# A change to a kernel

A Trainium2 kernel in raw Bass. Each change is traced through the code before it is run; then its result is given, and at the end why.

## The inputs

The reference program's inputs, by name, type and shape:

~~~text
L0_attn_u: float32 [2, 2048, 512]
L0_attn_W_in: float32 [1160, 512]
L0_attn_conv_w: float32 [640, 1, 4]
L0_attn_conv_b: float32 [640]
L0_attn_W_out: float32 [512, 512]
L0_attn_A_log: float32 [8]
L0_attn_D_param: float32 [8]
L0_attn_dt_bias: float32 [8]
L0_ffn_W_up: float32 [2048, 512]
L0_ffn_W_gate: float32 [2048, 512]
L0_ffn_W_down: float32 [512, 2048]
~~~

## The kernel

This version passes the check below. Parts that the changes do not touch are left out, as marked.

~~~python
from contextlib import ExitStack
import concourse.bass as bass
from concourse import mybir
F32 = mybir.dt.float32
F16 = mybir.dt.float16
F8 = mybir.dt.float8e4
ALU = mybir.AluOpType
ACT = mybir.ActivationFunctionType
AX = mybir.AxisListType
P = 128
B, L, D, E = 2, 2048, 512, 2048
H, N, HD = 8, 64, 64
KD, KE = D // P, E // P
TG = 512
CH = TG // P
NG = B * L // TG
GB = NG // B
# ... lines 18 to 24 left out
HT, HE, HK = TG // 2, D // 2, KE // 2
AS = 2.0 ** 7
A_MIN = -200.0
def macaron_kernel(nc, u, w_up, w_gate, w_down, w_in, w_out, conv_w, conv_b, head_par, out):
    top = ExitStack()
# ... lines 30 to 33 left out
    def sem(ctx, name):
        return ctx.enter_context(nc.semaphore(name))
    def sems(ctx, name, n):
        return [sem(ctx, f"{name}{i}") for i in range(n)]
    with top:
        xa = sb(top, "xa", [P, 3, CH, D])
        spare = sb(top, "spare", [P, 20 * D])
        ws = spare[:, 0:4096].bitcast(F8).rearrange("p (s k e) -> p s k e", s=4, k=2)
# ... lines 42 to 47 stand in the diff
        xn = sb(top, "xn", [P, CH, D])
        xnt = sb(top, "xnt", [P, KD, TG])
        xtp = [xnt[:, a:a + KD // 2, :].rearrange("p k t -> p (k t)").bitcast(F16) for a in (0, KD // 2)]
        xhi, xlo = (v.rearrange("p (c k t) -> p k c t", c=CH, k=KD) for v in xtp)
        ident = sb(top, "ident", [P, P])
        neg_half = sb(top, "neg_half", [P, CH])
        silu_scale = sb(top, "silu_scale", [P, 1])
        hid_scale = sb(top, "hid_scale", [P, 1])
        tern_done = sem(top, "tern_done")
        out_scale = sb(top, "out_scale", [P, 1])
        late = sb(top, "late", [P, KD * E])
        late_in = sem(top, "late_in")
# ... lines 60 to 72 left out
        def after(n):
            return n + 1
        def start_counts(eng, counting, head_start=()):
            ahead = dict(head_start)
            for s in counting:
                eng.sem_inc(s, 1 + ahead.get(s, 0))
        out_v = out.rearrange("(t p) d -> p t d", p=P)
        out_p = out.rearrange("(g p c) d -> g p (c d)", p=P, c=CH)
        def by_tile(ap):
            return ap.rearrange("p (c t) -> p c t", c=CH)
        def ffn_part(tag, first):
            ctx = ExitStack()
            with ctx:
                h = sb(ctx, tag + "h", [P, 2, 4, HT])
                sums = [behind.rearrange("p (s t) -> p s t", s=4), spare[:, 7680:8704].rearrange("p (s t) -> p s t", s=4)]
                hhi = sb(ctx, tag + "hhi", [P, HK, 7, HT], F16)
                hlo = sb(ctx, tag + "hlo", [P, HK, 7, HT], F16)
                stat = sb(ctx, tag + "stat", [P, CH, 6])
# ... lines 91 to 96 left out
                tr_both = ps(ctx, tag + "tr_ps", [P, 2 * TG])
                tr_ps = [tr_both[:, TG * i:TG * (i + 1)] for i in range(2)]
                NC = 1
                A_ps, B_ps, C_ps, E_ps, G_ps = up_ps, gate_ps[0], gate_ps[1], tr_ps[0], tr_ps[1]
# ... lines 101 to 110 left out
                ug_done = sem(ctx, tag + "ug_done")
                sil_done = sem(ctx, tag + "sil_done")
                hid_done = sems(ctx, tag + "hid_done", 2)
# ... lines 114 to 117 left out
                down_done = sem(ctx, tag + "down_done")
# ... lines 119 to 122 left out
                x_out = rows_out if first else sem(ctx, tag + "x_out")
                p_done = sem(ctx, tag + "p_done")
# ... lines 125 to 133 left out
                if first:
# ... lines 135 to 137 left out
                    raw_d = [flat_lo[:, 5 * 7 * HT:5 * 7 * HT + 4096].bitcast(F32), xn[:, :, :].rearrange("p c d -> p (c d)"),
                             spare[:, 16 * D:20 * D], xa[:, 2, :, :].rearrange("p c d -> p (c d)")]
# ... lines 140 to 152 left out
                    tr_done = sem(ctx, "tr_done")
# ... lines 154 to 164 left out
                done_before = ()
                if first:
                    done_before += ((sum_step, 4 * HK),)
                else:
                    done_before += ((stat_done, CH), (mv_done, 1), (var_done, 1), (rstd_done, 1))
                u_p = u.rearrange("(g p c) d -> g p (c d)", p=P, c=CH)
                raws = [(w_up, 0), (w_gate, 1), (w_down, 2)]
                def slot(g):
                    return (g if first else g + 2) % 3
# ... lines 174 to 240 left out
                def product_at(g, name, p):
# ... lines 242 to 245 left out
                    elif p < HK - 1:
# ... lines 247 to 255 left out
                def pair_sums_start(eng, ops, g, p):
                    A11, A12, A21, A22, (S1, S2, S3, S4) = sum_parts(g, p)
                    for half in range(2):
                        eng.wait_ge(hid_done[half], after(HK * g + p + 1))
# ... lines 260 to 263 left out
                    elif p:
# ... lines 265 to 267 left out
                    ops.tensor_tensor(S1, A21, A22, ALU.add).then_inc(sum_step, 1)
# ... lines 269 to 279 left out
                with nc.Block() as block:
                    @block.sync
                    def _(sp):
                        def turn_sums(g):
                            sp.wait_ge(rh_done, after(6 * (g - NC) + 6))
                            sp.wait_ge(rl_done, after(2 * (g - NC) + 2))
                            if g > NC:
                                sp.wait_ge(p_done, product_at(g - 1, "P4", HK - 1))
                            sp.sem_inc(sp_free, 1)
                            for dst, src in zip(xst, rows[g % 2]):
                                sp.dma_start_transpose(dst.rearrange("p (n t) -> p n t", t=P),
                                                       src.rearrange("p c o d -> p (c o d)")).then_inc(st_turned, 16)
                        def of_group(g):
                            return xa[:, slot(g), :, :].rearrange("p c d -> p (c d)")
                        def load(g, src):
                            sp.dma_start(of_group(g), src[g]).then_inc(x_in, 16)
                        def load_next(g):
                            sp.dma_start(xa[:, slot(g), :, :], out_v[:, 0:CH, :]).then_inc(x_in, 16)
                        def store(g):
                            sp.wait_ge(res_done, res_at(g, STEPS[-1]))
                            if first or g:
                                sp.dma_start(out_p[g], of_group(g)).then_inc(x_out, 16)
                            else:
                                sp.dma_start(out_v[:, 0:CH, :], xa[:, slot(0), :, :]).then_inc(x_out, 16)
                        def store_last(g):
                            at = STEPS[ORDER.index("P6")]
                            sp.wait_ge(res_done, res_at(g, at - 2))
                            sp.dma_start(out_p[g][:, 0:2 * D], xa[:, slot(g), 0:2, :].rearrange("p c d -> p (c d)"))\
                              .then_inc(x_out, 16)
                            for column, n in ((1, at), (0, STEPS[-1])):
                                sp.wait_ge(res_done, res_at(g, n))
                                cols = slice(HE * column, HE * (column + 1))
                                sp.dma_start(out_p[g].rearrange("p (c d) -> p c d", c=CH)[:, 2:4, cols], xa[:, slot(g), 2:4, cols])\
                                  .then_inc(x_out, 16)
                        if first:
                            load(0, u_p)
                            for w in (0, 1, 2):
                                for q in range(4):
                                    if (w, q) == (2, 1):
                                        sp.wait_ge(tr_done, after(KD))
                                    for a, b in ((0, 1024), (1024, 2048)) if (w, q) == (0, 3) else ((0, 2048),):
                                        sp.dma_start(raw_q(w, q)[:, a:b], raws[w][0][:, q * 2048 + a:q * 2048 + b])\
                                          .then_inc(raw_in[4 * w + q if a == 0 else 12], 16)
                            sp.wait_ge(x_in, 16)
                            load(1, u_p)
                            sp.wait_ge(tern_done, N_TERN)
# ... lines 326 to 331 stand in the diff
                            if NC <= g + 1 < NG:
                                turn_sums(g + 1)
                            if first and g + 1 == NG - 1:
                                sp.wait_ge(st_turned, 32 * (NG - NC))
                                sp.wait_ge(t_done, 16)
                                for dst, src in late_loads:
                                    sp.dma_start(dst, src[:, :]).then_inc(late_in, 16)
                            if first or g < NG - 1:
# ... lines 340 to 342 left out
                            if g < NG - 1:
                                sp.wait_ge(x_out, 16 * (g + 1))
                            if g + 3 < NG:
                                load(g + 3, u_p if first else out_p)
                            elif first and g + 3 == NG:
                                load_next(NG)
                        if not first:
                            sp.wait_ge(x_out, 16 * (NG + 2))
                    @block.gpsimd
                    def _(pool):
                        start_counts(pool, [rstd_done, *hla_done, *hlo_done], done_before)
                        if first:
# ... lines 355 to 372 left out
                        def t_sums(a, b):
                            B11, B21, B22, T4, T1, T2, T3 = (wd[:, i, :, :] for i in range(7))
                            for n in range(a, b):
# ... lines 376 to 378 left out
                                if n == 12:
                                    pool.wait_ge(down_done, after(7))
# ... lines 381 to 383 left out
                        def s_sum(i):
# ... lines 385 to 392 left out
                            dst, a, b, op = ((S1, A21, A22, ALU.add), (S2, S1, A11, ALU.subtract),
# ... lines 394 to 436 left out
                        if first:
# ... lines 438 to 442 left out
                        with pool.Fori(NC + first, NG - 2) as g:
# ... lines 444 to 447 left out
                    def _(act):
# ... lines 449 to 458 left out
                        def high_part(k):
                            act.wait_ge(tr_done, after(k + 1))
# ... lines 461 to 474 left out
                        def copy_transposed(k):
                            act.wait_ge(tr_done, after(KD + k + 1))
                            nc.scalar.activation(xnt[:, k, :], tr_ps[k % 2][:, :], ACT.Copy).then_inc(xlo_done[k % 2], 1)
# ... lines 478 to 488 left out
                        def silu(g, i):
# ... lines 490 to 494 left out
                            else:
                                act.wait_ge(ug_done, after(KE * g + i + 1))
# ... lines 497 to 514 left out
                        def hid_high_direct(p):
                            if p == 6:
                                act.wait_ge(abs_done, 12)
                            for i in range(2):
                                act.wait_ge(hid_done[i], after(p + 1))
                            nc.scalar.activation(hhi[:, p, 0:4, :], h[:, p % 2, :, :], ACT.Copy).then_inc(hhi_done, 2)
                        def hid_high(g, p):
                            for half in range(2):
                                act.wait_ge(hid_done[half], after(HK * g + p + 1))
# ... lines 524 to 563 left out
                        def up_first(g, p):
                            act.wait_ge(p_done, product_at(g, "P2", p))
# ... lines 566 to 568 left out
                        def up_second(g, p):
                            act.wait_ge(p_done, product_at(g, "P3", p))
                            nc.scalar.activation(h[:, p % 2, 2:4, :], two(B_ps[:, :]), ACT.Silu,
                                                 scale=silu_scale[:, 0:1]).then_inc(sil_done, 1)
                        def copy_p1(g, p):
                            act.wait_ge(p_done, product_at(g, "P1", p))
                            if p == 0:
                                act.wait_ge(hid_done[0], after(HK * g))
                            act.wait_ge(sil_done, after(KE * g + 2 * p))
                            nc.scalar.activation(B_ps[:, :], A_ps[p % 2][:, :], ACT.Copy).then_inc(u1_done, 1)
                        def copy_u2(g, p):
                            act.wait_ge(p_done, product_at(g, "P6", p))
                            for half in range(2 if p == 0 else 1):
                                act.wait_ge(hid_done[half], after(HK * g + p))
                            nc.scalar.activation(C_ps[:, :], B_ps[:, :], ACT.Copy).then_inc(u2_done, 1)
                        def copy_p5(g, p):
                            act.wait_ge(p_done, product_at(g, "P5", p))
                            act.wait_ge(c22_done, after(pair_of(g, p)))
                            nc.scalar.activation(p5_sb, E_ps[:, :], ACT.Copy).then_inc(c5_done, 1)
                        def seven(g):
# ... lines 589 to 605 left out
                            if g + 2 < NG:
                                for c in range(2):
                                    rows_high(g + 2, c)
                            if first and g == NG - 1:
                                for k in range(KD):
                                    copy_transposed(k)
                        if first:
# ... lines 613 to 615 left out
                        for g in range(NC, NG):
                            seven(g)
                    @block.vector
                    def _(dve):
# ... lines 620 to 625 stand in the diff
                            nc.vector.bn_stats(stat[:, c, :], xa[:, slot(g), c, :]).then_inc(stat_done, 1)
                        def variance(g):
                            for c in range(CH):
                                last = nc.vector.bn_aggr(mv[:, c, :], stat[:, c, :])
                            last.then_inc(mv_done, 1)
                            dve.wait_ge(mv_done, after(g + 1))
                            nc.vector.tensor_scalar(var[:, :], mv[:, :, 1], LN_EPS, None, ALU.add)\
                              .then_inc(var_done, 1)
                        def normal(g, c, dst):
                            return nc.vector.tensor_scalar(dst, xa[:, slot(g), c, :], mv[:, c, 0:1],
# ... lines 636 to 641 left out
                        def rows_start(g, c):
# ... lines 643 to 647 left out
                            elif first:
                                dve.wait_ge(tern_done, N_TERN)
                            normal(g, c, tr_ps[0][:, :]).then_inc(ln_step, 1)
                            normal(g, c + 2, spare[:, 8704:9216]).then_inc(ln_step, 1)
                        def rows_sums(g, c):
                            n = 6 * (2 * (g - NC) + c)
                            B12, B22, T2, T4 = (tst[:, i, :] for i in range(4))
                            B11, B21, T1, T3 = (tr_ps[i][:, a:a + HE] for i in range(2) for a in (0, HE))
                            if first and n == 0:
# ... lines 657 to 664 left out
                        def rows_low(g, c):
                            hi, lo = (rows[g % 2][i][:, c, :, :] for i in range(2))
                            for n, (to, src, of) in enumerate(((lo[:, 2:4, :], two(tr_ps[1][:, :]), hi[:, 2:4, :]),
                                                               (lo[:, 0:2, :], two(tr_ps[0][:, :]), hi[:, 0:2, :]),
# ... lines 669 to 676 left out
                        def hidden(g, i):
                            dve.wait_ge(sil_done, after(KE * g + i + 1))
                            if first:
                                dve.wait_ge(ug_done, after(i + 1))
                            at = halves(i, i // 2 % 2)
                            nc.vector.scalar_tensor_tensor(at, at, hid_scale[:, 0:1], two(gate_ps[i % 2][:, :]),
                                                           ALU.mult, ALU.mult).then_inc(hid_done[i % 2], 1)
                        def add_product(g, name):
                            j = ORDER.index(name)
                            dve.wait_ge(down_done, down_at(g, name))
                            for n, (row, column) in enumerate(PRODUCT[name][2]):
                                if n == 0 and j:
                                    dve.wait_ge(res_done, res_at(g, STEPS[j - 1]))
                                dst = xa[:, slot(g), 2 * row:2 * row + 2, HE * column:HE * (column + 1)]
                                src = bank(name).rearrange("p (m d) -> p m d", m=2)
                                nc.vector.scalar_tensor_tensor(dst, src, out_scale[:, 0:1], dst, ALU.mult, ALU.add)\
# ... lines 693 to 695 left out
                        def add_products(g, ln):
                            for name in ORDER:
                                add_product(g, name)
                                if ln == NG and name == "P2":
                                    normalize(NG, xn)
                                elif ln is not None and ln < NG:
                                    for do, c in STEPS_OF.get(name, ()):
                                        do(ln, c)
                            if g == NG - 2:
# ... lines 705 to 741 left out
                        def add_tile(t):
                            done = (0, 1, 2, STEPS[2], STEPS[-1])
                            dve.wait_ge(down_done, down_tile(t))
# ... lines 745 to 747 left out
                            nc.vector.scalar_tensor_tensor(dst, down_ps[:, D * (t % 2):D * (t % 2 + 1)], out_scale[:, 0:1],
                                                           dst, ALU.mult, ALU.add).then_inc(res_done, done[t + 1] - done[t])
# ... lines 750 to 771 left out
                        def up_sum(g, p):
# ... lines 773 to 775 left out
                            nc.vector.tensor_tensor(B_ps[:, :], B_ps[:, :], p5_sb, ALU.add).then_inc(u4_done, 1)
                        def gate_sum(g, p):
                            dve.wait_ge(p_done, product_at(g, "P7", p))
                            nc.vector.tensor_tensor(G_ps[:, :], C_ps[:, :], p5_sb, ALU.add).then_inc(c22_done, 1)
                        def hidden_second(g, p):
# ... lines 781 to 783 left out
                            nc.vector.scalar_tensor_tensor(at, at, hid_scale[:, 0:1], two(G_ps[:, :]), ALU.mult, ALU.mult)\
                              .then_inc(hid_done[1], 1)
                        def hidden_first(g, p):
                            dve.wait_ge(p_done, product_at(g, "P4", p))
                            dve.wait_ge(sil_done, after(KE * g + 2 * p + 1))
                            at = h[:, p % 2, 0:2, :]
                            nc.vector.scalar_tensor_tensor(at, at, hid_scale[:, 0:1], two(C_ps[:, :]), ALU.mult, ALU.mult)\
                              .then_inc(hid_done[0], 1)
                        def seven(g):
                            ln = g + 2 if g + 2 < NG else NG if first and g == NG - 1 else None
# ... lines 794 to 807 left out
                        if first:
# ... lines 809 to 819 left out
                        def abs_half(w, q):
                            for n, (at, a, b) in enumerate({(0, 2): ((5, 1024, 2048),), (0, 3): ((6, 512, 1024), (7, 1536, 2048)),
                                                            (1, 3): ((4, 1024, 2048),)}[w, q]):
                                dve.wait_ge(raw_in[12 if n else 4 * w + q], 16)
                                nc.vector.tensor_reduce(wsum[:, w, at:at + 1], raw_q(w, q)[:, a:b], AX.X, ALU.add,
                                                        apply_absolute_value=True).then_inc(abs_half_done, 1)
                        def abs_whole(w, q):
                            dve.wait_ge(raw_in[4 * w + q], 16)
                            nc.vector.tensor_reduce(wsum[:, w, q:q + 1], raw_q(w, q), AX.X, ALU.add,
                                                    apply_absolute_value=True).then_inc(abs_half_done, 1)
                        def weight_scale(w):
                            dve.wait_ge(sum_done, w + 1)
                            step(nc.vector.tensor_reduce(total[:, w:w + 1], scale_bank(w), AX.X, ALU.add))
                            for dst, by in ((half, 0.5), (nhalf, -0.5)):
# ... lines 834 to 836 left out
                                nc.vector.tensor_scalar(dst[:, w:w + 1], total[:, w:w + 1], by / (D * E), by * Q_EPS,
                                                        ALU.mult, ALU.add).then_inc(sc_done, 1)
                            dve.wait_ge(sc_done, steps[0])
                        def whole_scale(w):
                            step(nc.vector.tensor_scalar(scale[:, w:w + 1], total[:, w:w + 1], 1.0 / (D * E), Q_EPS,
                                                         ALU.mult, ALU.add))
# ... lines 843 to 866 left out
                        if first:
# ... lines 868 to 891 left out
                                combine(n)
                            direct_group(last_weights)
                        else:
                            group(0)
                        for g in range(NC, NG):
# ... lines 897 to 904 stand in the diff
                                if n:
                                    pe.wait_ge(c5_done, after(pair_of(NG, 0)))
                                    pe.wait_ge(hid_done[1], after(HK * NG))
                            if n:
                                pe.wait_ge(xlo_done[k % 2], after(2 * n + k // 2))
                            to = tr_ps[k % 2] if n else first_tr(k)
                            for c in range(CH):
                                last = nc.tensor.transpose(to[:, c * P:(c + 1) * P],
# ... lines 913 to 921 stand in the diff
                            if acc is None:
                                acc = (up_ps, gate_ps)[which][i % 2][:, :]
                            if first:
                                pe.wait_ge(tern_done, 1 + max(n for n, (v, q, e0, e1) in enumerate(TERNARY)
                                                              if v == which and q == e // 4 and e0 <= e % 4 * P < e1))
# ... lines 927 to 932 left out
                        def product(g, name, m, p0=0, p1=HK):
# ... lines 934 to 948 left out
                            if first and m == 0 and p0 == 0:
# ... lines 950 to 958 left out
                            if m == 1 and p1 == HK:
                                last.then_inc(down_done, 1)
# ... lines 961 to 973 left out
                        def down_tile_of(t, p0, p1):
# ... lines 975 to 993 left out
                            if p1 == HK:
                                last.then_inc(down_done, 1 if t < CH - 1 else 7 - t)
                        def direct_group(between):
                            for i in range(5, KE):
                                pe.wait_ge(sil_done, after(i - 1))
                                up_or_gate(i, 0).then_inc(up_done, 1)
                                pe.wait_ge(hid_done[i % 2], after(i // 2))
                                up_or_gate(i, 1).then_inc(ug_done, 1)
# ... lines 1002 to 1025 left out
                        def p1(g, p):
# ... lines 1027 to 1031 left out
                            of_pair(p, "P1", A_ps[p % 2], True).then_inc(p_done, 1)
                        def p2(g, p):
                            pe.wait_ge(u1_done, after(pair_of(g, p) + 1))
                            of_pair(p, "P2", A_ps[p % 2], False).then_inc(p_done, 1)
                        def p5(g, p):
# ... lines 1037 to 1039 left out
                            of_pair(p, "P5", E_ps, True).then_inc(p_done, 1)
                        def p6(g, p):
                            pe.wait_ge(u1_done, after(pair_of(g, p) + 1))
                            of_pair(p, "P6", B_ps, False).then_inc(p_done, 1)
                        def p7(g, p):
                            pe.wait_ge(u2_done, after(pair_of(g, p) + 1))
                            of_pair(p, "P7", C_ps, False).then_inc(p_done, 1)
                        def p3(g, p):
                            pe.wait_ge(u4_done, after(pair_of(g, p) + 1))
                            of_pair(p, "P3", B_ps, False).then_inc(p_done, 1)
                        def p4(g, p):
                            pe.wait_ge(c22_done, after(pair_of(g, p) + 1))
                            of_pair(p, "P4", C_ps, False).then_inc(p_done, 1)
# ... lines 1053 to 1081 left out
                        if first:
# ... lines 1083 to 1110 left out
                            for i in range(5):
                                if i > 1:
                                    pe.wait_ge(hid_done[i % 2], after(i // 2))
                                up_or_gate(i, 1).then_inc(ug_done, 1)
# ... lines 1115 to 1122 left out
        def ssm_part():
            ctx = ExitStack()
            with ctx:
# ... lines 1126 to 1165 left out
                out_ps = ps(ctx, "s_out", [P, D])
                x_in = sem(ctx, "s_x_in")
                r_in = sem(ctx, "s_r_in")
# ... lines 1169 to 1174 left out
                tr_done = sem(ctx, "s_tr_done")
# ... lines 1176 to 1201 left out
                out_done = sem(ctx, "s_out_done")
# ... lines 1203 to 1221 left out
                done_before = ((stat_done, CH), (mv_done, 1), (var_done, 1), (rstd_done, 1), (xn_done, 1), (tr_done, KD),
# ... lines 1223 to 1226 left out
                FIRST, LAST, BEHIND = (0, 0), (GB - 1, 1), (GB, 0)
                def w_conv(f, i):
                    return ((W_BC, 7, 8, 9, 10) if f is LAST else (7, 9, 10, 12, 14) if f is FIRST else (W_BC, 7, 8, 10, 13))[i]
                def w_z(f, i):
                    return ((11, 13, 14, 15) if f is LAST else (8, 11, 13, 15) if f is FIRST else (9, 11, 14, 15))[i]
# ... lines 1232 to 1259 left out
                EVE = (GB - 1, 0)
                def final(g, c):
                    return (g is EVE or g is LAST) and c == CH - 1
                def all_groups(eng, group):
# ... lines 1264 to 1266 left out
                    group(EVE, LAST, None)
                    group(LAST, None, BEHIND)
                with nc.Block() as block:
                    @block.sync
                    def _(sp):
                        def move_c(f):
                            n = order(f)
                            sp.wait_ge(xc_done, after(NCONV * n + 1))
                            for dst in (cz[half(0), f[1], :], cc[half(0), f[1], :], cc[half(1), f[1], :]):
                                sp.dma_start(dst, xc[N:2 * N, f[1], 4, :]).then_inc(cc_in, 16)
                        def load(f):
                            sp.wait_ge(xn_done, after(order(f)))
                            sp.dma_start(xa[:, 2, :, :], out_v[:, bass.ds(tile(f, 0), CH), :]).then_inc(x_in, 16)
                        def load_chunk(f, c):
                            sp.dma_start(xa[:, 0, c, :], out_v[:, bass.ds(tile(f, c), 1), :]).then_inc(r_in, 16)
                        def store_chunk(g, c):
                            q = CH * order(g) + c
                            sp.wait_ge(res_done, after(q + 1))
                            sp.dma_start(out_v[:, bass.ds(tile(g, c), 1), :], xa[:, 0, c, :]).then_inc(chunks_out, 16)
                        start_counts(sp, [], done_before)
# ... lines 1287 to 1289 left out
                        sp.wait_ge(rows_out, 16 * NG)
                        sp.wait_ge(set_done, N_SET)
                        move_c(FIRST)
                        def group(g, front, ahead):
                            if g is EVE:
                                load(BEHIND)
                            elif g is not LAST:
# ... lines 1297 to 1303 stand in the diff
                                    load_chunk(front, c)
                        all_groups(sp, group)
                        sp.wait_ge(cc_in, 48 * NG)
                    @block.gpsimd
                    def _(pool):
                        start_counts(pool, [rstd_done, am_high_done, am_done, dx_done, dtxe_done, cd_done], done_before)
# ... lines 1310 to 1340 left out
                        def group(g, front, ahead):
                            b = g[1]
                            for c in range(CH):
# ... lines 1344 to 1357 left out
                                if g is LAST and 0 < c < CH - 1:
# ... lines 1359 to 1366 left out
                                if (g is not LAST or c == 0) and c < CH - 1:
                                    masked(g, c + 1)
                                elif front is not None:
# ... lines 1370 to 1377 left out
                    def _(act):
                        start_counts(act, [*wide_free, pad_done, xc_done, exp_done, lx_done, ecb_done], done_before)
                        def copy_transposed(f, k):
                            bank, _ = wide_use(f, W_TR[k])
                            act.wait_ge(tr_done, after(KD * order(f) + k + 1))
                            nc.scalar.activation(xnt[:, k, :], wide[bank][:, :], ACT.Copy).then_inc(wide_free[bank], 1)
                        def high_parts(k0, k1):
                            act.wait_ge(z_in, after(KD * order(LAST) + CH))
                            for k in range(k0, k1):
                                act.wait_ge(tr_done, after(KD * order(BEHIND) + k + 1))
# ... lines 1388 to 1405 left out
                        def gate(f, i):
                            bank, _ = wide_use(f, w_z(f, i))
                            act.wait_ge(z_in, after(KD * order(f) + i + 1))
                            if f is LAST:
# ... lines 1410 to 1413 left out
                        def copy_dta(f, g):
                            act.wait_ge(dta_in, after(order(f) + 1))
                            if f is FIRST:
                                nc.scalar.activation(zs[:, f[1], KD - 1, :], out_ps[:, :], ACT.Copy).then_inc(first_dta_done, 1)
# ... lines 1418 to 1490 left out
                    def _(dve):
# ... lines 1492 to 1494 left out
                        def stats(f, c0=0, c1=CH):
                            dve.wait_ge(x_in, 16 * order(f))
                            for c in range(c0, c1):
                                nc.vector.bn_stats(stat[:, c, :], xa[:, 2, c, :]).then_inc(stat_done, 1)
                        def variance(f):
# ... lines 1500 to 1503 left out
                            nc.vector.tensor_scalar(var[:, :], mv[:, :, 1], LN_EPS, None, ALU.add).then_inc(var_done, 1)
                        def normalize(f, c0=0, c1=CH):
                            dve.wait_ge(rstd_done, after(order(f) + 1))
                            dve.wait_ge(tr_done, after(KD * order(f)))
# ... lines 1508 to 1517 left out
                        def taps(f, i):
# ... lines 1519 to 1521 left out
                            for t in range(TAPS - 1):
                                if t:
                                    dve.wait_ge(tap_done, after((TAPS - 1) * n + t))
                                nc.vector.scalar_tensor_tensor(xc[:, b, blk, :], xpad[:, t:t + TG], cvw[:, blk, t:t + 1],
                                                               xc[:, b, blk, :], ALU.mult, ALU.add).then_inc(tap_done, 1)
                        def softplus_start(f):
# ... lines 1528 to 1530 left out
                            nc.vector.tensor_reduce(dtv[:, :].rearrange("p (c h) -> p c h", h=H),
                                                    src[:, :].rearrange("p (c s n) -> p c n s", c=CH, n=DTW)[:, :, 0:H, :],
                                                    AX.X, ALU.add).then_inc(free, 1)
# ... lines 1534 to 1543 left out
                        def softplus_end(f, part):
# ... lines 1545 to 1551 left out
                            if part == 0:
                                dve.wait_ge(exp_done, after(n + 1))
                                step(nc.vector.tensor_scalar(r, dtv[:, :], 0.0, None, ALU.max))
                                step(nc.vector.tensor_scalar(v, u, 2.0, None, ALU.add))
# ... lines 1556 to 1559 left out
                                for odd in (13, 11, 9):
                                    step(nc.vector.scalar_tensor_tensor(p, p, 1.0 / odd, s2, ALU.add, ALU.mult))
                                assert count[0] == SP_HALF
                                return
                            for odd in (7, 5, 3):
                                step(nc.vector.scalar_tensor_tensor(p, p, 1.0 / odd, s2, ALU.add, ALU.mult))
                            step(nc.vector.scalar_tensor_tensor(p, p, 1.0, s, ALU.add, ALU.mult))
                            d = dt[:, f[1], :, :].rearrange("p c h -> p (c h)")
                            step(nc.vector.scalar_tensor_tensor(d, p, 2.0, r, ALU.mult, ALU.add))
# ... lines 1569 to 1575 left out
                        def residual(g, c):
                            q = CH * order(g) + c
                            dve.wait_ge(out_done, after(q + 1))
                            dve.wait_ge(r_in, 16 * (q + 1))
                            nc.vector.tensor_tensor(xa[:, 0, c, :], xa[:, 0, c, :], out_ps[:, :], ALU.add)\
                              .then_inc(res_done, 1)
                        def group(g, front, ahead):
                            b = g[1]
                            for c in range(CH):
# ... lines 1585 to 1606 left out
                                elif g is LAST:
                                    residual(EVE, CH - 1)
                                if c == 0 and front is not None:
                                    taps(front, 0)
                                if c == 3 and front is LAST:
# ... lines 1612 to 1622 left out
                                dve.wait_ge(out_done, after(q))
                                nc.vector.tensor_tensor(yv[:, :, :], y_ps, dx[:, :, :], ALU.add).then_inc(y1_done, 1)
# ... lines 1625 to 1637 left out
                                if g is LAST:
                                    taken(dve, g, w_z(g, c))
                                elif c == 0:
# ... lines 1641 to 1644 left out
                                if c in (1, 2) and front is not None and front is not LAST:
                                    softplus_end(front, c - 1)
                                if not final(g, c):
                                    dve.wait_ge(st_done, after(q + 1))
                                    dve.wait_ge(s1_done, after(q + 1))
                                    nc.vector.tensor_tensor(state[b], state[b], st_ps, ALU.add).then_inc(s2_done, 1)
                                if c == 0 and ahead is not None:
                                    stats(ahead, 0, CH // 2)
                                if c == 0 and front is not None:
                                    softplus_start(front)
                                if front is not None:
# ... lines 1656 to 1662 stand in the diff
                        dve.wait_ge(a_exp_done, 1)
                        nc.vector.tensor_scalar(a_neg[:, :], a_exp[:, :], -1.0, None, ALU.mult).then_inc(a_neg_done, 1)
                        dve.wait_ge(a_neg_done, 1)
                        taps(FIRST, 0)
# ... lines 1667 to 1680 left out
                    def _(pe):
# ... lines 1682 to 1685 left out
                        def transposes(f, k0, k1):
                            if k0 == 0:
                                pe.wait_ge(xn_done, after(order(f) + 1))
                            for k in range(k0, k1):
                                if f is BEHIND and k > 1:
                                    pe.wait_ge(lx_done, after(CH * order(LAST) + CH))
# ... lines 1692 to 1696 left out
                                last.then_inc(tr_done, 1)
# ... lines 1698 to 1708 left out
                        def project_dta(f):
                            acc = out_ps if f is FIRST else product(f, W_DTA)
# ... lines 1711 to 1724 left out
                        def project_z(f, i, m0=0, m1=KD):
                            acc = product(f, w_z(f, i)) if m0 == 0 else wide[wide_use(f, w_z(f, i))[0]]
                            if f is LAST:
# ... lines 1728 to 1737 left out
                        def sum_decays(f):
                            pe.wait_ge(a_done, after(order(f) + 1))
                            acc = out_ps if f is FIRST else product(f, w_dec(f))
# ... lines 1741 to 1820 left out
                        def project_out(g, c, k0=0, k1=KD):
                            q = CH * order(g) + c
                            if k0 == 0:
                                pe.wait_ge(y4_done, after(q + 1))
                                pe.wait_ge(res_done, after(q))
                            for k in range(k0, k1):
# ... lines 1827 to 1833 stand in the diff
                                    transposes(front, 0, 2)
                                    chunk_decays(g, c, front)
                                else:
                                    chunk_decays(g, c)
                                chunk_start(g, c)
                                if c:
                                    project_out(g, c - 1)
                                elif g is LAST:
                                    project_out(EVE, CH - 1, KD // 2, KD - 1)
# ... lines 1843 to 1845 left out
                                if front is not None:
                                    if c == 0:
                                        project_dta(front)
                                    if c == 3 and front is not LAST:
                                        sum_decays(front)
                                    if c:
                                        project_conv(front, c + 1, 0, KD // 2 if front is LAST else KD)
                                if g is LAST and c > 1:
                                    project_z(g, c, KD // 2, KD)
                                elif g is LAST and c == 0:
                                    project_out(EVE, CH - 1, KD - 1, KD)
# ... lines 1857 to 1860 left out
                                if front is LAST and c:
# ... lines 1862 to 1865 left out
                                elif front is not None and c:
                                    project_z(front, c - 1)
                                if g is LAST and c < CH - 1:
                                    project_z(g, c + 1, 0, KD // 2 if c else KD)
                                elif g is LAST:
                                    transposes(BEHIND, 0, KD // 2)
                                chunk_state(g, c)
                            if g is LAST:
                                transposes(BEHIND, KD // 2, KD)
                            if front is not None and front is not LAST:
                                project_z(front, CH - 1)
                            if g is EVE:
# ... lines 1878 to 1882 left out
                        start_counts(pe, [tr_done, conv_in, dta_in, dt_in, z_in, dec_in, seg_done, cb_done, bc_done, xt_done, y_done, st_done,
                                          out_done], done_before)
# ... lines 1885 to 1890 left out
                        project_conv(FIRST, 3)
                        project_z(FIRST, 2)
                        pe.wait_ge(set_done, N_SET)
                        sum_decays(FIRST)
                        project_conv(FIRST, 4)
                        project_z(FIRST, 3)
                        all_groups(pe, group)
        ffn_part("f1_", True)
        ssm_part()
        ffn_part("f2_", False)
def kernel(L0_attn_u, L0_attn_W_in, L0_attn_conv_w, L0_attn_conv_b, L0_attn_W_out, L0_attn_A_log, L0_attn_D_param,
           L0_attn_dt_bias, L0_ffn_W_up, L0_ffn_W_gate, L0_ffn_W_down):
    import numpy as np
    import concourse.bacc as bacc
    from concourse.bass_utils import run_bass_kernel_spmd
    def rows(w_t, blocks):
        n = w_t.shape[1]
# ... lines 1908 to 1930 left out
~~~

## The check

Each version is built for the chip and then run in the instruction-level simulator with its race detector on. The run must end, and the outputs must be finite and agree with the reference within bounds. A version can fail by a data race, a semaphore race, a deadlock, NaN or inf, wrong values, a read of memory that it has not written, or a refusal by the build. The simulator fills memory that was never written with NaN and refuses most reads of bytes that still belong to an earlier tile.

## Change 1, to the kernel above

~~~diff
--- before.py
+++ after.py
@@ -42,6 +42,8 @@
         s_done = sem(top, "s_done")
         rows_out = sem(top, "rows_out")
         chunks_out = sem(top, "chunks_out")
+        edge_out = sem(top, "edge_out")
+        edge_done = sem(top, "edge_done")
         wu = sb(top, "wu", [P, KD, E], F8)
         wg = sb(top, "wg", [P, KD, E], F8)
         wd = sb(top, "wd", [P, 7, HK, HE], F8)
@@ -326,6 +328,8 @@
                             load(2, u_p)
                         else:
                             load(2, out_p)
+                            sp.wait_ge(edge_done, 1)
+                            sp.dma_start(out_v[:, CH * NG - 1:CH * NG, :], xa[:, 0, CH - 1, :]).then_inc(chunks_out, 16)
                             sp.wait_ge(chunks_out, 16 * CH * NG)
                             load(1, out_p)
                         for g in range(NG):
@@ -620,6 +624,10 @@
                         start_counts(dve, [*hid_done, stat_done, mv_done, var_done, res_done, u4_done,
                                            c22_done, ln_step, rl_done, sum_step]
                                      + ([*xlo_done, xn_done] if first else []), done_before)
+                        if not first:
+                            dve.wait_ge(edge_out, 1)
+                            nc.vector.tensor_tensor(xa[:, 0, CH - 1, :], xa[:, 0, CH - 1, :], tr_ps[1], ALU.add)\
+                              .then_inc(edge_done, 1)
                         def stats(g, c):
                             if c == 0:
                                 dve.wait_ge(x_in, 16 * (g + 1) if first else 16 * max(g, 2))
@@ -897,8 +905,8 @@
                             seven(g)
                     @block.tensor
                     def _(pe):
-                        start_counts(pe, [ug_done, down_done, p_done]
-                                     + ([tr_done] if first else []), done_before)
+                        if first:
+                            start_counts(pe, [ug_done, down_done, p_done, tr_done], done_before)
                         def transposes(n, k):
                             if k == 0:
                                 pe.wait_ge(xn_done, after(n + 1))
@@ -913,9 +921,12 @@
                                                            xn[:, c, k * P:(k + 1) * P], ident[:, :])
                             last.then_inc(tr_done, 1)
                         def up_gate(g, i):
-                            pe.wait_ge(hid_done[i % 2], after(HK * g + i // 2))
+                            if i > 1:
+                                pe.wait_ge(hid_done[i % 2], after(HK * g + i // 2))
                             pe.sem_inc(pe_free, 1)
                             up_or_gate(i, 0)
+                            if i == 0:
+                                start_counts(pe, [ug_done, down_done, p_done], done_before)
                             up_or_gate(i, 1).then_inc(ug_done, 1)
                         def up_or_gate(i, which, k0=0, k1=KD, acc=None):
                             e, w = block_of(i), (wu, wg)[which]
@@ -1297,7 +1308,7 @@
                                 load(ahead)
                             if front is not None:
                                 move_c(front)
-                            for c in range(CH):
+                            for c in range(CH - 1 if g is LAST else CH):
                                 store_chunk(g, c)
                                 if front is not None:
                                     sp.wait_ge(chunks_out, 16 * (CH * order(g) + c + 1))
@@ -1656,7 +1667,9 @@
                                     taps(front, c + 1)
                             if g is LAST:
                                 low_parts(0, KD)
-                            if g is not EVE:
+                            if g is LAST:
+                                dve.wait_ge(r_in, 16 * CH * NG)
+                            elif g is not EVE:
                                 residual(g, CH - 1)
                         f1 = (0, 1)
                         dve.wait_ge(late_in, 16 * N_LATE)
@@ -1827,7 +1840,7 @@
                                 last = nc.tensor.matmul(out_ps[:, :], yv[:, k, :], wout[:, k, :],
                                                         start=(k == 0), stop=(k == KD - 1))
                             if k1 == KD:
-                                last.then_inc(out_done, 1)
+                                last.then_inc(edge_out if g is LAST and c == CH - 1 else out_done, 1)
                         def group(g, front, ahead):
                             for c in range(CH):
                                 if front is not None and c == 0:
~~~

### Trace

1. The hunks in order.
- Hunk 1: two new top-level semaphores, `edge_out` and `edge_done`.
- Hunk 2: SP of `f2_` waits `edge_done` 1, then stores `xa[:, 0, 3, :]` to `out_v` tile 31 on `chunks_out`.
- Hunk 3: DVE of `f2_` waits `edge_out` 1, adds `tr_ps[1]` into `xa[:, 0, 3, :]`, increments `edge_done`.
- Hunk 4: PE `start_counts` at the head of the block only when `first`.
- Hunk 5: `up_gate` drops the `hid_done` wait for i = 0, 1, and seeds `ug_done`, `down_done`, `p_done` after the first up matmuls.
- Hunk 6: SSM SP stores only chunks 0..2 of LAST.
- Hunk 7: SSM DVE replaces `residual(LAST, 3)` by a wait on `r_in` 16·4·8 = 512.
- Hunk 8: the last output matmul of LAST chunk 3 increments `edge_out` instead of `out_done`.

2. Constants. CH = 4, NG = 2·2048/512 = 8, GB = 4, LAST = (3, 1), EVE = (3, 0). There are 32 chunks; LAST chunk 3 is q = 31 if order(LAST) = 7, which fits `rows_out` 16·NG and `cc_in` 48·NG.

3. `chunks_out` count. The SSM part now issues 31 stores, giving 496. The new store in `f2_` adds 16, giving 512. `sp.wait_ge(chunks_out, 16 * CH * NG)` needs 512, reached only when all 32 have landed. Inside the LAST group `front` is None, so the intermediate waits are not issued there. The count is met exactly.

4. `r_in` wait. `load_chunk` runs for every `front` inside the group loop; LAST's four chunks are loaded while g is EVE. The old `residual(LAST, 3)` waited `16 * (q + 1)` = 512, the same value as the new wait. So `xa[:, 0, 3, :]` has landed before DVE reaches the new add, which comes later on the same queue.

5. `out_done` now stops one short. The printed waits are `after(q)` before the `yv` add, highest q = 31, needing 31 increments, which `project_out` of chunks 0..30 supply; and `residual` for q ≤ 30, needing `after(q + 1)` ≤ after(31). `res_done` is waited by `project_out` at `after(q)` = after(31) and by `store_chunk` up to q = 30 at after(31); residuals 0..30 give that. No printed wait hangs.

6. Does `tr_ps[1]` of `f2_` hold the bytes of `out_ps`? The matmul writes `out_ps = ps(ctx, "s_out", [P, D])`, 512 fp32, one bank, allocated in the SSM context. The new read is `tr_ps[1] = tr_both[:, 512:1024]`, a different tensor named `f2_tr_ps`, allocated after the SSM context closed. The FFN part uses `up_ps` (A_ps indexed `p % 2`, two banks), `gate_ps` (two), `down_ps` (`D * (t % 2)`, two) and `tr_both`, written last of the printed ones: eight banks, with `tr_ps[1]` plausibly bank 7. `s_out` is the last allocation before the SSM semaphores, plausibly bank 7 too. The `ps` helper and the other allocations are left out, so the physical alias cannot be fixed from the lines.

7. Who writes `tr_ps[1]` under its own name in `f2_` before the new read? The add is the first DVE data instruction of the block, right after `start_counts`. Writers of `tr_ps[1]` in this part: `gate_sum` into `G_ps` (DVE, later in program order), `rows_sums` B21/T3 views (later), PE `transposes` with n > 0 (tied to `tr_done`, which exists only `if first`). None precedes the add. So the add reads 2 KiB per partition of a tensor that `f2_` has not yet written; the bytes were last written as `s_out` (or another SSM tile if the alias is off). The check names this case: it refuses most reads of bytes that still belong to an earlier tile. The passing code carries data across parts through top-level tensors (`xa`, `xnt`, `spare`, `late`), which keep their name; the printed lines show no cross-part read through a re-allocated PSUM tensor.

8. Operand legality of the add. One PSUM input, one SBUF input, fp32 [128, 512] each, output in SBUF in place. The Trainium skill, "PSUM — Partial Sum Buffer", allows a VectorE instruction one tensor input from PSUM. The form matches the old `residual`, and `tr_ps[1]` is already an AP slice. The build accepts it.

9. Ordering of the add. `edge_out` is attached to the last matmul of the group, and matmuls complete in program order, so the bank is complete when the wait passes. The store waits `edge_done`. Does `load(2, out_p)` collide? In `f2_`, slot(g) = (g + 2) % 3: slot(2) = 1, slot(1) = 0, slot(0) = 2. `load(2)` writes slot 1, not slot 0. `load(1)` writes slot 0 after `chunks_out` 512, which includes the new store's read of slot 0. The later reads of group 7 from `out_p` come on SP after that wait. Later DVE writes of `tr_ps[1]` come behind DVE's own waits that follow the add, such as the one on `mv_done` in `variance`.

10. PE against the add: PE in `f2_` writes `up_ps` and `gate_ps` at once; if `s_out` lay in one of those banks the read of `tr_ps[1]` would still be of another tensor. PE writes `E_ps` = `tr_ps[0]`, a different bank, much later.

11. The dropped `hid_done` waits. For g = 0 (NC = 1 makes group 0 the only direct group), i = 0, 1 waited `after(0)` = 1, the seed value posted by DVE's `start_counts`. That wait ordered PE behind DVE's start of the block. Now `up_or_gate(0, 0)` writes `up_ps[0]` without that wait, and reads `xhi`/`xlo`, whose low parts DVE writes in `low_parts(0, KD)`. The matmul loop of `up_or_gate` (lines 927 to 932) and the calls of `up_gate` are left out; whether ACT or DVE still read an SSM bank that `up_ps` reuses is not traced here. A data race here is possible, not shown.

12. The moved seeds. `ug_done` gets its 1 by a sequencer increment before `up_or_gate(0, 1).then_inc(ug_done, 1)` is issued, so `after(1)` = 2 still needs both. `down_done` and `p_done` are seeded long before their first increments. If `up_gate` ran with i = 0 more than once, the seed would double; with NC = 1 it runs for group 0 only, and the first part uses `direct_group`. The seeds hold.

13. Weighing. Counts close in steps 3 to 5, 9 and 12. Step 11 leaves a possible race. Step 7 is certain on every schedule: the first DVE data instruction of `f2_` reads `tr_ps[1]` before anything writes it under that name, relying on the leftover `out_ps` contents. The forecast is a refused read of bytes that belong to the earlier tile; a pass needs the simulator to accept this aliased PSUM read in raw Bass.

Verdict before the run: it reads memory that it has not written, or goes out of bounds (chance of passing: 22 in 100).

### Result

The version read memory that it had not written, or went out of bounds.

~~~text
RuntimeError: Attempt to read data for psum tensor f2_tr_ps (id: 18) accessed memory that's potentially conflicting with
  - s_out (line 33, 
~~~

## Why change 1 failed

Another version passed the same check. Against the failing version:

~~~diff
--- before.py
+++ after.py
@@ -82,7 +82,7 @@
         out_p = out.rearrange("(g p c) d -> g p (c d)", p=P, c=CH)
         def by_tile(ap):
             return ap.rearrange("p (c t) -> p c t", c=CH)
-        def ffn_part(tag, first):
+        def ffn_part(tag, first, edge=None):
             ctx = ExitStack()
             with ctx:
                 h = sb(ctx, tag + "h", [P, 2, 4, HT])
@@ -626,7 +626,7 @@
                                      + ([*xlo_done, xn_done] if first else []), done_before)
                         if not first:
                             dve.wait_ge(edge_out, 1)
-                            nc.vector.tensor_tensor(xa[:, 0, CH - 1, :], xa[:, 0, CH - 1, :], tr_ps[1], ALU.add)\
+                            nc.vector.tensor_tensor(xa[:, 0, CH - 1, :], xa[:, 0, CH - 1, :], edge[:, :], ALU.add)\
                               .then_inc(edge_done, 1)
                         def stats(g, c):
                             if c == 0:
@@ -1908,9 +1908,9 @@
                         project_conv(FIRST, 4)
                         project_z(FIRST, 3)
                         all_groups(pe, group)
+                return out_ps
         ffn_part("f1_", True)
-        ssm_part()
-        ffn_part("f2_", False)
+        ffn_part("f2_", False, ssm_part())
 def kernel(L0_attn_u, L0_attn_W_in, L0_attn_conv_w, L0_attn_conv_b, L0_attn_W_out, L0_attn_A_log, L0_attn_D_param,
            L0_attn_dt_bias, L0_ffn_W_up, L0_ffn_W_gate, L0_ffn_W_down):
     import numpy as np
~~~

The change moves the last residual add of the SSM part into `f2_`. The matmul that raises `edge_out` writes `out_ps = ps(ctx, "s_out", [P, D])`, but the new add reads `tr_ps[1]`, columns 512 to 1023 of `tr_both = ps(ctx, tag + "tr_ps", [P, 2 * TG])`. That tensor is allocated after the SSM context closed. The add is the first VectorE data instruction of the block, so nothing has written those bytes as `f2_tr_ps`; they still belong to `s_out`, the pair the message names. The deciding rule is the checker's, stated under "The check": most reads of bytes that still belong to an earlier tile are refused, and this VectorE add is such a read.

The repair has `ssm_part` end with `return out_ps`, passes it as `edge`, and reads `edge[:, :]`. The read now names the tensor that was written. If the overlap is exact, the address is unchanged and only the name differs.

On a chip the read is ordered by `edge_out` on the last matmul, and the Trainium skill, "PSUM — Partial Sum Buffer", states that PSUM data persist until overwritten. With a whole-bank overlap, which is likely since the part of the message that is shown names `s_out` alone and both are 512 fp32 wide, only the checker objects; not run on a chip.

The trace in hindsight. Step 7 decided it: the add reads `tr_ps[1]` before any write under that name. One detail in it is false: it names the "`rows_sums` B21/T3 views" as writers of `tr_ps[1]`, but the unpacking `B11, B21, T1, T3 = (tr_ps[i][:, a:a + HE] for i in range(2) for a in (0, HE))` puts B21 in `tr_ps[0]`, so the views of `tr_ps[1]` are T1 and T3; the conclusion does not change. Recounted, 496 + 16 = 512 and slots 1, 0, 2 stand. Step 6 guessed the alias from left-out allocations; the message confirms the overlap with `s_out`, not the bank number. As to step 11, the passing version leaves the `hid_done` waits dropped, so the simulator found no race there. It also keeps the moved seeds of step 12.

To carry over. When a change moves the read of a PSUM result across the end of an allocation context, check that the reader names the tensor the matmul wrote, not a later tensor assumed to lie in the same bank.
